# A change to a kernel

A Trainium2 kernel in raw Bass. Each change is traced through the code before it is run; then its result is given, and at the end why.

## The inputs

The reference program's inputs, by name, type and shape:

~~~text
L0_attn_x: float32 [8, 512, 128]
L0_attn_w_attn: float32 [128, 384]
L0_attn_b_attn: float32 [384]
L0_attn_w_proj: float32 [128, 128]
L0_attn_b_proj: float32 [128]
L0_ffn_router_w: float32 [128, 8]
L0_ffn_expert_bias: float32 [8]
L0_ffn_w1: float32 [8, 128, 128]
L0_ffn_w2: float32 [8, 128, 128]
L0_ffn_w3: float32 [8, 128, 128]
L0_ffn_sw1: float32 [128, 128]
L0_ffn_sw2: float32 [128, 128]
L0_ffn_sw3: float32 [128, 128]
~~~

## The kernel

This version passes the check below. Parts that the changes do not touch are left out, as marked.

~~~python
import concourse.bass as bass
from concourse import mybir
from contextlib import ExitStack
F32 = mybir.dt.float32
BF16 = mybir.dt.bfloat16
I32 = mybir.dt.int32
ALU = mybir.AluOpType
ACT = mybir.ActivationFunctionType
AX = mybir.AxisListType.X
B, T, C = 8, 512, 128
H = 16
HD = C // H
P = 128
QT = T // P
NT = B * QT
NE = 8
PARTS = 3
KROWS = PARTS * PARTS * HD
KTAU = KROWS + PARTS
ROWSETS = H * QT
CH = 4
TOP = 8
NJ = NE + 1
HALF = T // 2
TILES = 2 * NJ
LAG = 2
SLACK = -0.1
EARLY = 3
TAU_LATENCY = 8
TRANSPOSED_WAIT = 0.5
RELU = 0.6
BEHIND = 2
NORM = 2
SORT = 13
ROUTE = 19
MASKED = -1e30
EPS = 1e-5
SBANKS = 3
NEWTON = 24
FEW = 3
CLOSE = 3e-6
JOBS = 40
SCALE = 1.0 / float(HD) ** 0.5
class Batch:
    def __init__(self, n):
        self.n, self.pair, self.p = n, n // 2, n % 2
BATCHES = [Batch(n) for n in range(B)]
def tiles_of_transposed(g):
    for j in range(4):
        yield 0, [(j, 0)]
    for j in range(4):
        yield 1, [(j, 1), (j, 3)]
    for j in (0, 2):
        yield 2, [(j, 2), (j + 1, 2)]
class Order:
    PE = dict(up=0.85, down=0.43, transposed=0.22, turn_out=0.9, turn_x1=0.9, logits=1.7, project_x=0.9,
              project_qk=0.85, project_v=1.7, project_y=1.7, turn_gates=0.2, count_short=0.1, turn_tau=0.2)
    DVE = dict(sort=22.5, residual=2.2, sum_out=2.2, scale_x1=1.1, scale_out=1.1, flags=1.2, route=0.1, fix=1.3)
    SCORES_PE, SCORES_DVE = 0.054, 0.13
    SCORES_PE0, SCORES_DVE0 = 0.054, 0.27
    TIMES_V = (0.92, 0.92, 0.43)
    EXPERT_POOL = 1.48
    def __init__(self):
        self.items = []
        self.pe = self.dve = self.pool = self.act = 0.0
        self.relu = [0.0, 0.0]
        self.banks = [0.0] * SBANKS
        self.hidden = []
        self.batch, self.row = None, 0
    def add(self, kind, b, *args):
        if b is None:
            return
        self.items.append((kind, b) + args)
        if kind == "scores":
            keys = args[0] % QT + 1
            self.pe = max(self.pe, self.banks[0]) + self.SCORES_PE * keys + self.SCORES_PE0
            self.dve = max(self.dve, self.pe) + self.SCORES_DVE * keys + self.SCORES_DVE0
            self.banks = self.banks[1:] + [self.dve]
            return
        if kind == "up":
            self.pool = max(self.pool, self.pe + 1.4) + self.EXPERT_POOL
            self.hidden.append(self.pool)
        elif kind == "down":
            self.pe = max(self.pe, self.hidden.pop(0))
        elif kind == "transposed":
            self.pe = max(self.pe, self.relu[0])
            self.act = max(self.act, self.pe + TRANSPOSED_WAIT) + RELU
            self.relu = [self.relu[1], self.act]
        elif kind == "times_v":
            self.pe += self.TIMES_V[args[1]]
        self.pe += self.PE.get(kind, 0.0)
        self.dve += self.DVE.get(kind, 0.0)
    def scores_of(self, b):
        self.batch, self.row = b, 0
    def scores(self, n=1):
        for _ in range(n):
            if self.batch and self.row < ROWSETS:
                self.add("scores", self.batch, self.row)
                self.row += 1
                if self.row == ROWSETS:
                    self.add("sort", self.batch)
    def fill(self):
        ready = max(self.pe, self.relu[0]) + SLACK
        while self.batch and self.row < ROWSETS and self.banks[0] <= ready:
            self.scores()
            ready = max(self.pe, self.relu[0]) + SLACK
def schedule():
    def known(n):
        return BATCHES[n] if 0 <= n < B else None
    order = Order()
    add = order.add
    def project(b):
        yield add("project_x", b)
        yield add("project_qk", b, 0)
        yield add("project_qk", b, 1)
        yield add("project_v", b)
        add("second_parts", b)
        yield add("store_parts", b)
    def choose(b):
        yield add("turn_x1", b)
        yield None
        yield add("logits", b)
        yield None
        yield add("route", b, 0)
        add("route", b, 1)
        yield add("softmax", b)
        yield None
        for step in range(2, ROUTE):
            yield add("route", b, step)
        yield add("turn_gates", b)
    def experts(b):
        for j in range(TILES + LAG):
            if j < TILES:
                add("up", b, j)
            if j >= LAG:
                add("down", b, j - LAG)
            yield
# ... lines 138 to 155 left out
    for s in range(-1, B + 2):
# ... lines 157 to 159 left out
            expert = experts(o)
        if o and s < B:
            while order.pe < order.dve - EARLY and next(expert, True) is None:
                pass
        add("count_short", b)
        order.pe = max(order.pe, order.dve)
        add("residual", f)
        add("flags", b)
        next(expert, None)
        add("fix", b)
        order.pe = max(order.pe, order.dve)
        add("turn_tau", b)
        add("scale_x1", f)
        tau_sent = order.pe + TAU_LATENCY
        for _ in expert:
            order.fill()
        add("pad_v", b)
        add("load_residual", b)
        add("bias_residual", b)
        while b and c and order.pe < tau_sent and order.row < ROWSETS:
            order.scores()
        order.fill()
        add("copy_out", o)
        chosen, projected = choose(f), project(p)
        if s == B - 1:
            add("turn_out", o)
            add("sum_out", o)
            expert = experts(f)
            for n, _ in enumerate(attention(b)):
                if n == 30:
                    add("scale_out", o)
                next(chosen, None)
                if next(chosen, True):
                    next(expert, None)
        else:
            for n, _ in enumerate(attention(b)):
                order.fill()
# ... lines 197 to 215 left out
def program(nc, x, w_attn, b_attn, w_proj, b_proj, router_w, expert_bias, w1, w2, w3, sw1, sw2, sw3, out):
    q_parts = nc.dram_tensor("q_parts", (B, PARTS, C, T), BF16).ap()
    k_parts = nc.dram_tensor("k_parts", (B, PARTS, C, T), BF16).ap()
    gates_dram = nc.dram_tensor("gates_t", (NT * NE, P), F32).ap()
    ctx = ExitStack()
    with ctx:
        def sb(name, shape, dt=F32):
            return ctx.enter_context(nc.sbuf_tensor(name, shape, dt))
        def ps(name):
            return ctx.enter_context(nc.psum_tensor(name, [P, T], F32))
        def sem(name):
            return ctx.enter_context(nc.semaphore(name))
# ... lines 228 to 235 left out
        minus_half = sb("minus_half", [P, QT])
# ... lines 237 to 256 left out
        top = sb("top", [P, ROWSETS, CH, TOP])
# ... lines 258 to 273 left out
        fix_over2 = sb("fix_over2", [P, T], BF16)
        fix_open = sb("fix_open", [P, 1], BF16)
        open_i = sb("open_i", [1, 1], I32)
        tau_t = sb("tau_t", [ROWSETS, P])
        tau_rest = sb("tau_rest", [ROWSETS, P])
        tau_parts = sb("tau_parts", [ROWSETS, PARTS, P], BF16)
        y_sb = sb("y_sb", [P, T])
        x_res = sb("x_res", [P, QT, C])
        summed = sb("summed", [P, QT, C])
        stats = sb("stats", [P, QT, 6])
        moments = sb("moments", [P, QT, 2])
        shifted = sb("shifted", [P, QT])
        rstd = sb("rstd", [P, QT])
        x1 = [sb(f"x1_{i}", [P, QT, C]) for i in range(3)]
        x1_t = sb("x1_t", [P, T])
        score = sb("score", [P, QT, NE])
        biased = sb("biased", [P, QT, NE])
        equal = sb("equal", [P, QT, NE])
        chosen = [sb(f"chosen{k}", [P, QT, NE]) for k in range(2)]
        most = sb("most", [P, QT])
        gates = sb("gates", [P, QT, NE])
        g_t = sb("g_t", [QT * NE, P])
        gate = [sb(f"gate{i}", [P, QT // 2, NE, P]) for i in range(2)]
        silu = [sb(f"silu{i}", [P, HALF]) for i in range(2)]
        lin = [sb(f"lin{i}", [P, HALF]) for i in range(2)]
        hid = [sb(f"hid{i}", [P, HALF]) for i in range(LAG + 1)]
        o_t = sb("o_t", [P, T])
        f_summed = sb("f_summed", [P, QT, C])
        f_stats = sb("f_stats", [P, QT, 6])
        f_moments = sb("f_moments", [P, QT, 2])
        f_shifted = sb("f_shifted", [P, QT])
        f_rstd = sb("f_rstd", [P, QT])
        s_ps = [ps(f"s_ps{i}") for i in range(SBANKS)]
        t_ps = [ps(f"t_ps{i}") for i in range(2)]
        y_ps = ps("y_ps")
        misc = ps("misc")
        work = ps("work")
        consts = sem("consts")
        rows_of_ones = sem("rows_of_ones")
        v_zeroed = sem("v_zeroed")
        bias_scaled = sem("bias_scaled")
        first_loaded = sem("first_loaded")
        loaded = sem("loaded")
        x_loaded = sem("x_loaded")
# ... lines 318 to 347 left out
        residual_read = sem("residual_read")
        norm_step = sem("norm_step")
        var_shifted = sem("var_shifted")
        rstd_ready = sem("rstd_ready")
        x1_ready = sem("x1_ready")
        x1_turned = sem("x1_turned")
        x1_copied = sem("x1_copied")
        logits_ready = sem("logits_ready")
        route_step = sem("route_step")
        exped = sem("exped")
        gates_turned = sem("gates_turned")
        gates_copied = sem("gates_copied")
        gates_stored = sem("gates_stored")
        gate_loaded = [sem(f"gate_loaded{i}") for i in range(2)]
        up_ready = sem("up_ready")
        up_act = sem("up_act")
        gate_step = sem("gate_step")
        hid_ready = sem("hid_ready")
        down_done = sem("down_done")
        o_copied = sem("o_copied")
        o_turned = sem("o_turned")
        o_read = sem("o_read")
        f_norm_step = sem("f_norm_step")
        f_var_shifted = sem("f_var_shifted")
        f_rstd_ready = sem("f_rstd_ready")
        result_ready = sem("result_ready")
        sent = sem("sent")
        block = ctx.enter_context(nc.Block())
        items = schedule()
        CONSTS = 13
        LATER_LOADS = 11
        def each(eng, parts_of):
            for kind, b, *args in items:
                if kind in parts_of:
                    parts_of[kind](b, *args)
        def banks_of_experts(b):
            if b.n >= B - 2:
                return s_ps[0], s_ps[1], s_ps[2]
            return work, t_ps[0], t_ps[1]
        def flagged_tiles(eng, body):
            listed = eng.value_load(plan_i[0:1, 0:1], min_val=0, max_val=TOP)
            with eng.If(listed):
                with eng.Fori(0, listed) as i:
                    body(eng.value_load(list_i[0:1, bass.ds(i, 1)], min_val=0, max_val=ROWSETS - 1))
                more = eng.value_load(plan_i[0:1, 1:2], min_val=0, max_val=1)
                with eng.If(more):
                    with eng.Fori(0, ROWSETS) as r:
                        flag = eng.value_load(short_i[0:1, bass.ds(r, 1)], min_val=0, max_val=1)
                        with eng.If(flag):
                            body(r)
        def take_turn(eng, sem):
            eng.wait_ge(sem, 1)
            eng.sem_clear(sem)
        @block.sync
        def _(sp):
            def load_x(b):
                sp.dma_start(x_in[:], x[b.n].rearrange("(t p) c -> p t c", p=P)).then_inc(x_loaded, 16)
# ... lines 405 to 413 left out
            for dst, shared, routed in ((wu, sw1, w1), (wv, sw3, w3), (wd, sw2, w2)):
                sp.dma_start(dst[:, 0, :], shared).then_inc(loaded, 16)
                sp.dma_start(dst[:, 1:NJ, :], routed.rearrange("e p n -> p e n")).then_inc(loaded, 16)
            def project_x(b):
                if b.n + 1 < B:
                    sp.wait_ge(pre_ready, 4 * b.n + 1)
                    load_x(BATCHES[b.n + 1])
            def store_parts(b):
                for i in range(PARTS):
                    if i == 0:
                        sp.wait_ge(pre_act, 8 * b.n + 5)
                    elif i == 1:
                        sp.wait_ge(pre_act, 8 * b.n + 8)
                    else:
                        sp.wait_ge(pre_pool, 4 * b.n + 4)
                    for j, dst in enumerate((q_parts, k_parts)):
                        to = bass.AP(dst.tensor, (b.n * PARTS + i) * (C * T), [[T, H], [H * T, HD], [1, T]])
                        sp.dma_start(to, parts[j][:, i, :]).then_inc(stored, 16)
            def load_stacks(b):
# ... lines 433 to 439 left out
                for u in range(PARTS):
                    src = bass.AP(q_parts.tensor, base + u * C * T, [[0, PARTS], [H * T, HD], [1, H * T]])
                    sp.dma_start(q_st[p][24 * u:24 * u + 24, :], src).then_inc(stacks[p], 16)
                src = bass.AP(k_parts.tensor, base, [[0, PARTS], [H * T, PARTS * HD], [1, H * T]])
                sp.dma_start(k_st[p][0:KROWS, :], src).then_inc(stacks[p], 16)
            def turn_tau(b):
                sp.wait_ge(tau_pool, 2 * b.n + 2)
                for i in range(PARTS):
                    sp.dma_start(q_st[b.p][KROWS + i:KROWS + i + 1, :].rearrange("a (r t) -> a r t", t=P),
                                 tau_parts[:, i, :]).then_inc(tau_rows, 16)
            def load_residual(b):
                sp.wait_ge(residual_read, b.n)
                sp.dma_start(x_res[:], x[b.n].rearrange("(t p) c -> p t c", p=P)).then_inc(res_loaded, 16)
            def turn_gates(b):
                sp.wait_ge(gates_copied, b.n + 1)
                rows = QT * NE
                sp.dma_start(gates_dram[b.n * rows:(b.n + 1) * rows, :], g_t[:]).then_inc(gates_stored, 16)
                sp.wait_ge(gates_stored, 16 * b.n + 16)
                sp.wait_ge(hid_ready, TILES * b.n)
                for i in range(2):
                    size = rows // 2 * P
                    src = bass.AP(gates_dram.tensor, (2 * b.n + i) * size, [[0, P], [1, size]])
                    sp.dma_start(gate[i][:].rearrange("p t e n -> p (t e n)"), src).then_inc(gate_loaded[i], 16)
            def scale_out(b):
                sp.wait_ge(result_ready, b.n + 1)
                sp.dma_start(out[b.n].rearrange("(t p) c -> p t c", p=P), f_summed[:]).then_inc(sent, 16)
            each(sp, dict(project_x=project_x, store_parts=store_parts, load_stacks=load_stacks,
                          turn_tau=turn_tau, load_residual=load_residual, turn_gates=turn_gates,
# ... lines 468 to 470 left out
        def _(pool):
            nc.gpsimd.memset(ident[:], 0.0).then_inc(consts, 1)
            pool.wait_ge(consts, 1)
            nc.gpsimd.affine_select(out=ident[:], in_=ident[:], compare_op=ALU.not_equal, fill=1.0,
                                    base=0, pattern=[[-1, P]], channel_multiplier=1).then_inc(consts, 1)
            nc.gpsimd.memset(mask_q[:], 0.0).then_inc(consts, 1)
            nc.gpsimd.memset(restart[:], 1.0).then_inc(consts, 1)
            pool.wait_ge(consts, 4)
            nc.gpsimd.affine_select(out=mask_q[:], in_=mask_q[:], compare_op=ALU.is_ge, fill=MASKED,
                                    base=T - P, pattern=[[-1, 2 * T - P]],
                                    channel_multiplier=1).then_inc(consts, 1)
            nc.gpsimd.memset(restart[:, :, 0:1], 0.0).then_inc(consts, 1)
            nc.gpsimd.tensor_copy(ident16[:], ident[:]).then_inc(consts, 1)
            nc.gpsimd.memset(minus_half[:], -0.5).then_inc(consts, 1)
            nc.gpsimd.memset(ones_col[:], 1.0).then_inc(consts, 1)
            nc.gpsimd.memset(zeros[:], 0.0).then_inc(consts, 1)
            nc.gpsimd.iota(countdown[:], pattern=[[-1, ROWSETS]], base=ROWSETS, channel_multiplier=0,
                           allow_small_or_imprecise_dtypes=True).then_inc(consts, 1)
# ... lines 489 to 494 left out
            def project_qk(b, j):
                pool.wait_ge(pre_act, 8 * b.n + 3 + 2 * j)
                nc.gpsimd.tensor_tensor(rest[j][:], rest[j][:], parts[j][:, 0, :], ALU.subtract
                                        ).then_inc(pre_pool, 1)
            def second_parts(b):
                for j in range(2):
                    pool.wait_ge(pre_act, 8 * b.n + 7 + j)
                    nc.gpsimd.tensor_tensor(parts[j][:, 2, :], rest[j][:], parts[j][:, 1, :], ALU.subtract
                                            ).then_inc(pre_pool, 1)
            def turn_tau(b):
                pool.wait_ge(tau_act, 3 * b.n + 2)
                nc.gpsimd.tensor_tensor(tau_rest[:], tau_t[:], tau_parts[:, 0, :], ALU.subtract).then_inc(tau_pool, 1)
                pool.wait_ge(tau_act, 3 * b.n + 3)
                nc.gpsimd.tensor_tensor(tau_parts[:, 2, :], tau_rest[:], tau_parts[:, 1, :],
                                        ALU.subtract).then_inc(tau_pool, 1)
            def pad_v(b):
                if b.n == 0:
                    pool.wait_ge(v_zeroed, 1)
                    pool.wait_ge(loaded, LATER_LOADS * 16)
                pool.wait_ge(av_done, 12 * b.n)
                pool.wait_ge(pre_act, 8 * b.n + 6)
                for r in range(4):
                    dst = v_pad[:].rearrange("p k (j r) c -> p k j r c", r=4)[:, :, :, r, HD * r:HD * r + HD]
                    src = v_nat[b.n % 3][:].rearrange("p k (j r d) -> p k j r d", r=4, d=HD)[:, :, :, r, :]
                    bias = bias_v[:].rearrange("p (j r d) -> p j r d", r=4, d=HD)[:, :, r, :]
                    bias = bias.unsqueeze(1).broadcast_to([P, QT, 4, HD])
                    last = nc.gpsimd.tensor_tensor(dst, src, bias, ALU.add)
                last.then_inc(v_padded, 1)
            def bias_residual(b):
                pool.wait_ge(res_loaded, 16 * b.n + 16)
                nc.gpsimd.tensor_tensor(x_res[:], x_res[:], bias_y[:].unsqueeze(1).broadcast_to([P, QT, C]),
                                        ALU.add).then_inc(res_biased, 1)
            def mask(b, g, blk):
                pool.wait_ge(p_ready, JOBS * b.n + 10 * g + (4, 8, 10)[blk])
                for kt in ((0,), (1, 3), (2,))[blk]:
                    at = T - P if kt == 3 else 0
                    on_diagonal = p_t[blk][:, :, at:at + P]
                    last = nc.gpsimd.affine_select(out=on_diagonal, in_=on_diagonal, compare_op=ALU.is_ge,
                                                   fill=0.0, base=0, pattern=[[0, 4], [1, P]],
                                                   channel_multiplier=-1)
                last.then_inc(p_masked, 1)
            def one_over_deviation(b, step, moments, shifted, var_shifted, rstd, ready):
                pool.wait_ge(step, NORM * b.n + NORM)
                nc.gpsimd.tensor_scalar(shifted[:], moments[:, :, 1], EPS, None, ALU.add).then_inc(var_shifted, 1)
                pool.wait_ge(var_shifted, b.n + 1)
                nc.gpsimd.tensor_tensor(rstd[:], shifted[:], minus_half[:], ALU.pow).then_inc(ready, 1)
            def residual(b):
                one_over_deviation(b, norm_step, moments, shifted, var_shifted, rstd, rstd_ready)
            def sum_out(b):
                one_over_deviation(b, f_norm_step, f_moments, f_shifted, f_var_shifted, f_rstd, f_rstd_ready)
            def up(b, j):
                half, k, h = j // NJ, j % NJ, hid[j % (LAG + 1)]
                pool.wait_ge(up_act, 2 * TILES * b.n + 2 * j + 2)
                if b.n or j > LAG:
                    pool.wait_ge(down_done, TILES * b.n + j - LAG)
                product = nc.gpsimd.tensor_tensor(h[:], silu[j % 2][:], lin[j % 2][:], ALU.mult)
                if k:
                    product.then_inc(gate_step, 1)
                    pool.wait_ge(gate_step, 2 * NE * b.n + half * NE + k)
                    if k == 1:
                        pool.wait_ge(gate_loaded[half], 16 * b.n + 16)
                    h3 = h[:].rearrange("p (t n) -> p t n", n=P)
                    product = nc.gpsimd.tensor_tensor(h3, h3, gate[half][:, :, k - 1, :], ALU.mult)
                product.then_inc(hid_ready, 1)
            each(pool, dict(project_qk=project_qk, second_parts=second_parts, turn_tau=turn_tau,
                            pad_v=pad_v, bias_residual=bias_residual, mask=mask, residual=residual, sum_out=sum_out, up=up))
        @block.tensor
        def _(pe):
            pe.wait_ge(consts, 2)
            pe.wait_ge(first_loaded, 32)
            pe.sem_inc(s_free, SBANKS)
            pe.sem_inc(fix_done, 1)
            def project_x(b):
                pe.wait_ge(x_loaded, 16 * b.n + 16)
                if b.n:
                    pe.wait_ge(pre_act, 8 * b.n - 2)
                if b.n > 3:
                    pe.wait_ge(o_read, b.n - 3)
                for t in range(QT):
                    last = nc.tensor.transpose(work[:, t * P:(t + 1) * P], x_in[:, t, :], ident[:])
                last.then_inc(pre_ready, 1)
            def project_qk(b, j):
                pe.wait_ge(pre_act, 8 * b.n + 1 + 2 * j)
                nc.tensor.matmul(work[:], w_sb[:, j * C:(j + 1) * C], x_t[:], start=True, stop=True
                                 ).then_inc(pre_ready, 1)
            def project_v(b):
                pe.wait_ge(pre_act, 8 * b.n + 5)
                for t in range(QT):
                    last = nc.tensor.matmul(work[:, t * P:(t + 1) * P], x_t[:, t * P:(t + 1) * P],
                                            w_sb[:, 2 * C:3 * C], start=True, stop=True)
                last.then_inc(pre_ready, 1)
            def scores(b, r):
                p, h, qt = b.p, r // QT, r % QT
                if r == 0:
                    pe.wait_ge(stacks[p], 64 * b.pair + 64)
                    pe.wait_ge(consts, CONSTS)
                    pe.wait_ge(loaded, LATER_LOADS * 16)
                pe.wait_ge(s_free, ROWSETS * b.n + r + 1)
                bank = s_ps[(b.n * ROWSETS + r) % SBANKS]
                w = (qt + 1) * P
                nc.tensor.matmul(bank[:, 0:w], q_st[p][0:KROWS, h * T + qt * P:h * T + qt * P + P],
                                 k_st[p][0:KROWS, h * T:h * T + w], start=True, stop=False)
                nc.tensor.matmul(bank[:, w - P:w], ident16[:], mask_q[:, T - P:T], start=False, stop=True
                                 ).then_inc(s_ready, 1)
            def count_short(b):
                pe.wait_ge(tau_ready, b.n + 1)
                pe.wait_ge(residual_read, b.n)
                nc.tensor.matmul(misc[0:1, 0:ROWSETS], ones_col[:], short[:], start=True, stop=True
                                 ).then_inc(short_counted, 1)
            def fix(b):
                pe.wait_ge(flags_ready, b.n + 1)
                def scores_to_fix(r):
                    p = b.p
                    take_turn(pe, fix_done)
                    pe.wait_ge(y_copied, b.n)
                    nc.tensor.matmul(misc[:], q_st[p][0:KROWS, bass.ds(r * P, P)],
                                     k_st[p][0:KROWS, bass.ds(r // QT * T, T)], start=True, stop=False)
                    nc.tensor.matmul(misc[:], ident16[:], mask_q[:, bass.ds((QT - 1 - r % QT) * P, T)],
                                     start=False, stop=True).then_inc(fix_scores, 1)
                    take_turn(pe, fix_tried)
                    nc.tensor.matmul(y_ps[0:1, 0:1], fix_open[:], ones_col[:], start=True, stop=True
                                     ).then_inc(fix_counted, 1)
                flagged_tiles(pe, scores_to_fix)
            def turn_tau(b):
                pe.wait_ge(tau_final, b.n + 1)
                nc.tensor.transpose(misc[0:ROWSETS, 0:P], neg_tau[:], ident[:]).then_inc(tau_turned, 1)
# ... lines 621 to 636 left out
            def times_v(b, g, blk):
                pe.wait_ge(p_masked, 12 * b.n + 3 * g + blk + 1)
                if g == 0 and blk == 0:
                    pe.wait_ge(v_padded, b.n + 1)
                    pe.wait_ge(y_copied, b.n)
                for kt in ((0,), (1, 3), (2,))[blk]:
                    w, at = T - kt * P, 3 * P if kt == 3 else 0
                    for j in range(4):
                        last = nc.tensor.matmul(y_ps[32 * j:32 * j + 32, kt * P:T], v_pad[:, kt, 4 * j + g, :],
                                                p_t[blk][:, j, at:at + w],
                                                start=(g == 0 and blk == 0), stop=(g == 3 and blk == 2))
                last.then_inc(av_done, 1)
            def project_y(b):
                pe.wait_ge(y_copied, b.n + 1)
                pe.wait_ge(gates_copied, b.n)
                for t in range(QT):
                    last = nc.tensor.matmul(misc[:, t * P:(t + 1) * P], y_sb[:, t * P:(t + 1) * P], wp_sb[:],
                                            start=True, stop=True)
                last.then_inc(y_projected, 1)
            def turn_x1(b):
                pe.wait_ge(x1_ready, b.n + 1)
                if b.n + 1 < B:
                    pe.wait_ge(tau_act, 3 * (b.n + 1) + 2)
                for t in range(QT):
                    last = nc.tensor.transpose(misc[:, t * P:(t + 1) * P], x1[b.n % 3][:, t, :], ident[:])
                last.then_inc(x1_turned, 1)
            def logits(b):
                pe.wait_ge(x1_copied, b.n + 1)
                for t in range(QT):
                    last = nc.tensor.matmul(misc[:, t * NE:(t + 1) * NE], x1_t[:, t * P:(t + 1) * P], rw[:],
                                            start=True, stop=True)
                last.then_inc(logits_ready, 1)
            def turn_gates(b):
                pe.wait_ge(route_step, ROUTE * b.n + ROUTE)
                nc.tensor.transpose(misc[0:QT * NE, 0:P], gates[:].rearrange("p t e -> p (t e)"), ident[:]
                                    ).then_inc(gates_turned, 1)
            def up(b, j):
                half, k = j // NJ, j % NJ
                if j == 0 and b.n >= B - 2:
                    pe.wait_ge(s_free, ROWSETS * B + SBANKS)
                elif j == 0:
                    pe.wait_ge(o_read, b.n)
                    if b.n + 3 < B:
                        pe.wait_ge(pre_act, 8 * (b.n + 3) + 6)
                if j > 1:
                    pe.wait_ge(up_act, 2 * TILES * b.n + 2 * j - 2)
                bank = banks_of_experts(b)[j % 2]
                xs = x1_t[:, half * HALF:(half + 1) * HALF]
                nc.tensor.matmul(bank[:, 0:HALF], wu[:, k, :], xs, start=True, stop=True)
                nc.tensor.matmul(bank[:, HALF:T], wv[:, k, :], xs, start=True, stop=True).then_inc(up_ready, 1)
            def down(b, j):
                half, k = j // NJ, j % NJ
                pe.wait_ge(hid_ready, TILES * b.n + j + 1)
                if j == 0:
                    pe.wait_ge(o_copied, b.n)
                *_, o_ps = banks_of_experts(b)
                nc.tensor.matmul(o_ps[:, half * HALF:(half + 1) * HALF], wd[:, k, :], hid[j % (LAG + 1)][:],
                                 start=k == 0, stop=k == NJ - 1).then_inc(down_done, 1)
            def turn_out(b):
                pe.wait_ge(o_copied, b.n + 1)
                pe.wait_ge(o_read, b.n)
                for t in range(QT):
                    last = nc.tensor.transpose(work[:, t * P:(t + 1) * P], o_t[:, t * P:(t + 1) * P], ident[:])
                last.then_inc(o_turned, 1)
# ... lines 701 to 705 left out
        def _(act):
            act.wait_ge(first_loaded, 32)
            nc.scalar.mul(bias_qk[:, 0:1], bias_qk[:, 0:1], SCALE).then_inc(bias_scaled, 1)
            act.wait_ge(bias_scaled, 1)
            def project_x(b):
                act.wait_ge(pre_ready, 4 * b.n + 1)
                nc.scalar.copy(x_t[:], work[:]).then_inc(pre_act, 1)
            def project_qk(b, j):
                act.wait_ge(pre_ready, 4 * b.n + 2 + j)
                if j == 0:
                    act.wait_ge(stored, 96 * b.n)
                scale = SCALE if j == 0 else 1.0
                for dst in (rest[j][:], parts[j][:, 0, :]):
                    nc.scalar.activation(dst, work[:], ACT.Identity, bias=bias_qk[:, j:j + 1], scale=scale
                                         ).then_inc(pre_act, 1)
            def project_v(b):
                act.wait_ge(pre_ready, 4 * b.n + 4)
                if b.n > 2:
                    act.wait_ge(v_padded, b.n - 2)
                nc.scalar.copy(v_nat[b.n % 3][:].rearrange("p t c -> p (t c)"), work[:]).then_inc(pre_act, 1)
            def second_parts(b):
                for j in range(2):
                    act.wait_ge(pre_pool, 4 * b.n + j + 1)
                    nc.scalar.copy(parts[j][:, 1, :], rest[j][:]).then_inc(pre_act, 1)
            def turn_tau(b):
                act.wait_ge(tau_turned, b.n + 1)
                act.wait_ge(tau_pool, 2 * b.n)
                nc.scalar.copy(tau_t[:], misc[0:ROWSETS, 0:P]).then_inc(tau_act, 1)
                act.wait_ge(tau_rows, 48 * b.n)
                nc.scalar.copy(tau_parts[:, 0, :], misc[0:ROWSETS, 0:P]).then_inc(tau_act, 1)
                act.wait_ge(tau_pool, 2 * b.n + 1)
                nc.scalar.copy(tau_parts[:, 1, :], tau_rest[:]).then_inc(tau_act, 1)
            def transposed(b, n, g, blk, tiles):
                if b.n or g:
                    act.wait_ge(av_done, 12 * b.n + 3 * g + blk - 2)
                act.wait_ge(t_ready, JOBS * b.n + n + 1)
                j = tiles[0][0]
                if blk == 2:
                    dst, src = p_t[2][:, j:j + 2, :], t_ps[n % 2][:].rearrange("p (a n) -> p a n", a=2)
                else:
                    dst, src = p_t[blk][:, j, :], t_ps[n % 2][:]
                nc.scalar.activation(dst, src, ACT.Relu).then_inc(p_ready, 1)
            def copy_y(b):
                act.wait_ge(av_done, 12 * b.n + 12)
                act.wait_ge(y_projected, b.n)
                nc.scalar.copy(y_sb[:], y_ps[:]).then_inc(y_copied, 1)
            def turn_x1(b):
                act.wait_ge(x1_turned, b.n + 1)
                act.wait_ge(up_ready, TILES * b.n)
                nc.scalar.copy(x1_t[:], misc[:]).then_inc(x1_copied, 1)
            def softmax(b):
                act.wait_ge(route_step, ROUTE * b.n + 2)
                nc.scalar.activation(score[:], score[:], ACT.Exp).then_inc(exped, 1)
            def turn_gates(b):
                act.wait_ge(gates_turned, b.n + 1)
                act.wait_ge(gates_stored, 16 * b.n)
                nc.scalar.copy(g_t[:], misc[0:QT * NE, 0:P]).then_inc(gates_copied, 1)
            def up(b, j):
                act.wait_ge(up_ready, TILES * b.n + j + 1)
                if b.n or j > 1:
                    act.wait_ge(hid_ready, TILES * b.n + j - 1)
                bank = banks_of_experts(b)[j % 2]
                nc.scalar.activation(silu[j % 2][:], bank[:, 0:HALF], ACT.Silu).then_inc(up_act, 1)
                nc.scalar.copy(lin[j % 2][:], bank[:, HALF:T]).then_inc(up_act, 1)
            def copy_out(b):
                *_, o_ps = banks_of_experts(b)
                act.wait_ge(down_done, TILES * b.n + TILES)
                act.wait_ge(o_turned, b.n)
                nc.scalar.copy(o_t[:], o_ps[:]).then_inc(o_copied, 1)
            each(act, dict(project_x=project_x, project_qk=project_qk, project_v=project_v,
                           second_parts=second_parts, turn_tau=turn_tau, transposed=transposed,
                           copy_y=copy_y, turn_x1=turn_x1, softmax=softmax, turn_gates=turn_gates, up=up,
                           copy_out=copy_out))
        @block.vector
        def _(dve):
            for i in range(2):
                nc.vector.memset(k_st[i][64:96, :], 1.0).then_inc(rows_of_ones, 1)
            nc.vector.memset(v_pad[:], 0.0).then_inc(v_zeroed, 1)
            dve.wait_ge(consts, CONSTS)
            dve.wait_ge(loaded, LATER_LOADS * 16)
            def chain(sem, b, per):
                n = [0]
                def link(ins):
                    n[0] += 1
                    assert n[0] <= per
                    ins.then_inc(sem, 1)
                    dve.wait_ge(sem, per * b.n + n[0])
                return link
            def scores(b, r):
                dve.wait_ge(s_ready, ROWSETS * b.n + r + 1)
                w = (r % QT + 1) * P
                chunks = s_ps[(b.n * ROWSETS + r) % SBANKS][:, 0:w].rearrange("p (n c) -> p c n", c=CH)
                for k in range(CH):
                    last = nc.vector.max(top[:, r, k, :], chunks[:, k, :])
                last.then_inc(s_free, 1)
            def by_rows(ap):
                return ap.rearrange("p (r i) -> p r i", i=2 * TOP)
            def every_row(table):
                return table[:].unsqueeze(1).broadcast_to([P, ROWSETS, 2 * TOP])
            def thresholds(b):
                link = chain(sort_step, b, SORT)
                dve.wait_ge(s_free, ROWSETS * b.n + SBANKS + ROWSETS)
                def exchange(dst, src, size, stride, count):
                    s = src[:, 0:count].rearrange("p (g a s) -> p g a s", a=2, s=stride)
                    d = dst[:, 0:count].rearrange("p (g a s) -> p g a s", a=2, s=stride)
                    nc.vector.tensor_tensor(d[:, :, 0, :], s[:, :, 0, :], s[:, :, 1, :], ALU.max)
                    link(nc.vector.tensor_tensor(d[:, :, 1, :], s[:, :, 0, :], s[:, :, 1, :], ALU.min))
                pairs = top[:].rearrange("p r (m a) i -> p (r m) a i", a=2)
                merged = m_a[:].rearrange("p (g a i) -> p g a i", a=2, i=TOP)
                nc.vector.tensor_tensor(merged[:, :, 0, :], pairs[:, :, 0, :], pairs[:, :, 1, ::-1], ALU.max)
                link(nc.vector.tensor_tensor(merged[:, :, 1, :], pairs[:, :, 0, :], pairs[:, :, 1, ::-1], ALU.min))
                exchange(m_b, m_a, TOP, 4, ROWSETS * CH * TOP)
                exchange(m_a, m_b, TOP, 2, ROWSETS * CH * TOP)
                exchange(m_b, m_a, TOP, 1, ROWSETS * CH * TOP)
# ... lines 820 to 838 left out
                nc.vector.tensor_tensor(short[:], last_kept[:], tau[:], ALU.is_gt).then_inc(tau_ready, 1)
            def flags(b):
                link = chain(flag_step, b, 3)
                dve.wait_ge(short_counted, b.n + 1)
# ... lines 843 to 853 left out
            def newton_step():
                nc.vector.scalar_tensor_tensor(out=fix_over[:], in0=misc[:], scalar=fix_tau[:, 0:1], in1=zeros[:],
                                               op0=ALU.subtract, op1=ALU.max, accum_out=fix_sum[:, 0:1])
                nc.vector.tensor_scalar(fix_over2[:], misc[:], fix_tau[:, 0:1], 0.0,
                                        ALU.is_gt, ALU.add, accum_out=fix_sum[:, 1:2])
                dve.drain()
                nc.vector.reciprocal(fix_sum[:, 1:2], fix_sum[:, 1:2])
                nc.vector.tensor_scalar(fix_sum[:, 0:1], fix_sum[:, 0:1], 1.0, None, ALU.subtract)
                dve.drain()
                nc.vector.scalar_tensor_tensor(out=fix_tau[:], in0=fix_sum[:, 0:1], scalar=fix_sum[:, 1:2],
                                               in1=fix_tau[:], op0=ALU.mult, op1=ALU.add)
                dve.drain()
            def fix(r):
                nc.vector.tensor_copy(fix_tau[:], tau[:, bass.ds(r, 1)])
                take_turn(dve, fix_scores)
# ... lines 869 to 882 left out
            def fix_thresholds(b):
                flagged_tiles(dve, fix)
                nc.vector.tensor_scalar(neg_tau[:], tau[:], -1.0, None, ALU.mult).then_inc(tau_final, 1)
            def normalise_moments(link, total, stats, moments):
                for t in range(QT):
                    last = nc.vector.bn_stats(stats[:, t, :], total[:, t, :])
                link(last)
                for t in range(QT):
                    last = nc.vector.bn_aggr(moments[:, t, :], stats[:, t, :])
                link(last)
            def residual(b):
                dve.wait_ge(y_projected, b.n + 1)
                dve.wait_ge(res_biased, b.n + 1)
                nc.vector.tensor_tensor(summed[:], misc[:].rearrange("p (t c) -> p t c", c=C), x_res[:],
                                        ALU.add).then_inc(residual_read, 1)
                dve.wait_ge(residual_read, b.n + 1)
                normalise_moments(chain(norm_step, b, NORM), summed, stats, moments)
            def scale_x1(b):
                dve.wait_ge(rstd_ready, b.n + 1)
                for t in range(QT):
                    last = nc.vector.tensor_scalar(x1[b.n % 3][:, t, :], summed[:, t, :],
                                                   moments[:, t, 0:1], rstd[:, t:t + 1], ALU.subtract, ALU.mult)
                last.then_inc(x1_ready, 1)
                dve.wait_ge(x1_ready, b.n + 1)
            logits_ps = misc[:, 0:QT * NE].rearrange("p (t e) -> p t e", e=NE)
            def over_experts(ap):
                return ap.unsqueeze(2).broadcast_to([P, QT, NE])
            def over_tiles(ap):
                return ap.unsqueeze(1).broadcast_to([P, QT, NE])
            def route(b, step):
                dve.wait_ge(route_step, ROUTE * b.n + step)
                if step == 0:
                    dve.wait_ge(logits_ready, b.n + 1)
                    ins = nc.vector.tensor_reduce(most[:], logits_ps, AX, ALU.max)
                elif step == 1:
                    ins = nc.vector.tensor_tensor(score[:], logits_ps, over_experts(most[:]), ALU.subtract)
                elif step == 2:
                    dve.wait_ge(exped, b.n + 1)
                    ins = nc.vector.tensor_reduce(most[:], score[:], AX, ALU.add)
                elif step == 3:
                    ins = nc.vector.reciprocal(most[:], most[:])
                elif step == 4:
                    ins = nc.vector.tensor_tensor(score[:], score[:], over_experts(most[:]), ALU.mult)
                elif step == 5:
# ... lines 927 to 933 left out
                elif step in (9, 15):
                    ins = nc.vector.tensor_reduce(most[:], equal[:], AX, ALU.max)
                elif step in (10, 16):
                    ins = nc.vector.tensor_tensor(chosen[step // 16][:], equal[:], over_experts(most[:]),
                                                  ALU.is_equal)
                elif step == 11:
                    ins = nc.vector.scalar_tensor_tensor(out=biased[:], in0=chosen[0][:], scalar=MASKED,
                                                         in1=biased[:], op0=ALU.mult, op1=ALU.add)
                elif step == 17:
                    ins = nc.vector.tensor_tensor(gates[:], chosen[0][:], chosen[1][:], ALU.add)
                else:
                    ins = nc.vector.tensor_tensor(gates[:], gates[:], score[:], ALU.mult)
                ins.then_inc(route_step, 1)
            def sum_out(b):
                dve.wait_ge(o_turned, b.n + 1)
                dve.wait_ge(sent, 16 * b.n)
                nc.vector.tensor_tensor(f_summed[:], work[:].rearrange("p (t c) -> p t c", c=C), x1[b.n % 3][:],
                                        ALU.add).then_inc(o_read, 1)
                dve.wait_ge(o_read, b.n + 1)
                normalise_moments(chain(f_norm_step, b, NORM), f_summed, f_stats, f_moments)
            def scale_out(b):
                dve.wait_ge(f_rstd_ready, b.n + 1)
                for t in range(QT):
                    last = nc.vector.tensor_scalar(f_summed[:, t, :], f_summed[:, t, :], f_moments[:, t, 0:1],
                                                   f_rstd[:, t:t + 1], ALU.subtract, ALU.mult)
                last.then_inc(result_ready, 1)
                dve.wait_ge(result_ready, b.n + 1)
            each(dve, dict(scores=scores, sort=thresholds, flags=flags, fix=fix_thresholds, residual=residual,
                           scale_x1=scale_x1, route=route, sum_out=sum_out,
                           scale_out=scale_out))
_INS = ["L0_attn_x", "L0_attn_w_attn", "L0_attn_b_attn", "L0_attn_w_proj", "L0_attn_b_proj",
        "L0_ffn_router_w", "L0_ffn_expert_bias", "L0_ffn_w1", "L0_ffn_w2", "L0_ffn_w3",
        "L0_ffn_sw1", "L0_ffn_sw2", "L0_ffn_sw3"]
def kernel(**inputs):
    import numpy as _np
    import concourse.bacc as _bacc
    from concourse import mybir as _mybir
    from concourse.bass_utils import run_bass_kernel_spmd as _run
    nc = _bacc.Bacc("TRN2", target_bir_lowering=False, num_devices=1)
    arrays, args = {}, []
    for name in _INS:
        a = _np.ascontiguousarray(inputs[name])
        arrays[f"in_{name}"] = a
        args.append(nc.dram_tensor(f"in_{name}", a.shape, _mybir.dt.from_np(a.dtype), kind="ExternalInput").ap())
    args.append(nc.dram_tensor("out_0", (B, T, C), _mybir.dt.float32, kind="ExternalOutput").ap())
# ... lines 979 to 982 left out
~~~

## The check

Each version is built for the chip and then run in the instruction-level simulator with its race detector on. The run must end, and the outputs must be finite and agree with the reference within bounds. A version can fail by a data race, a semaphore race, a deadlock, NaN or inf, wrong values, a read of memory that it has not written, or a refusal by the build. The simulator fills memory that was never written with NaN and refuses most reads of bytes that still belong to an earlier tile.

## Change 1, to the kernel above

~~~diff
--- before.py
+++ after.py
@@ -55,7 +55,7 @@
 class Order:
     PE = dict(up=0.85, down=0.43, transposed=0.22, turn_out=0.9, turn_x1=0.9, logits=1.7, project_x=0.9,
               project_qk=0.85, project_v=1.7, project_y=1.7, turn_gates=0.2, count_short=0.1, turn_tau=0.2)
-    DVE = dict(sort=22.5, residual=2.2, sum_out=2.2, scale_x1=1.1, scale_out=1.1, flags=1.2, route=0.1, fix=1.3)
+    DVE = dict(sort=22.5, residual=2.2, sum_out=2.2, flags=1.2, route=0.1, fix=1.3)
     SCORES_PE, SCORES_DVE = 0.054, 0.13
     SCORES_PE0, SCORES_DVE0 = 0.054, 0.27
     TIMES_V = (0.92, 0.92, 0.43)
@@ -169,10 +169,10 @@
         add("fix", b)
         order.pe = max(order.pe, order.dve)
         add("turn_tau", b)
-        add("scale_x1", f)
         tau_sent = order.pe + TAU_LATENCY
         for _ in expert:
             order.fill()
+        add("scale_x1", f)
         add("pad_v", b)
         add("load_residual", b)
         add("bias_residual", b)
@@ -283,6 +283,7 @@
         stats = sb("stats", [P, QT, 6])
         moments = sb("moments", [P, QT, 2])
         shifted = sb("shifted", [P, QT])
+        minus_mean = sb("minus_mean", [P, QT])
         rstd = sb("rstd", [P, QT])
         x1 = [sb(f"x1_{i}", [P, QT, C]) for i in range(3)]
         x1_t = sb("x1_t", [P, T])
@@ -302,6 +303,7 @@
         f_stats = sb("f_stats", [P, QT, 6])
         f_moments = sb("f_moments", [P, QT, 2])
         f_shifted = sb("f_shifted", [P, QT])
+        f_minus_mean = sb("f_minus_mean", [P, QT])
         f_rstd = sb("f_rstd", [P, QT])
         s_ps = [ps(f"s_ps{i}") for i in range(SBANKS)]
         t_ps = [ps(f"t_ps{i}") for i in range(2)]
@@ -362,6 +364,7 @@
         up_ready = sem("up_ready")
         up_act = sem("up_act")
         gate_step = sem("gate_step")
+        product_ready = sem("product_ready")
         hid_ready = sem("hid_ready")
         down_done = sem("down_done")
         o_copied = sem("o_copied")
@@ -533,29 +536,39 @@
                                                    fill=0.0, base=0, pattern=[[0, 4], [1, P]],
                                                    channel_multiplier=-1)
                 last.then_inc(p_masked, 1)
-            def one_over_deviation(b, step, moments, shifted, var_shifted, rstd, ready):
+            def one_over_deviation(b, step, moments, shifted, minus_mean, var_shifted, rstd, ready):
                 pool.wait_ge(step, NORM * b.n + NORM)
                 nc.gpsimd.tensor_scalar(shifted[:], moments[:, :, 1], EPS, None, ALU.add).then_inc(var_shifted, 1)
-                pool.wait_ge(var_shifted, b.n + 1)
-                nc.gpsimd.tensor_tensor(rstd[:], shifted[:], minus_half[:], ALU.pow).then_inc(ready, 1)
+                nc.gpsimd.tensor_scalar(minus_mean[:], moments[:, :, 0], -1.0, None, ALU.mult).then_inc(var_shifted, 1)
+                pool.wait_ge(var_shifted, 3 * b.n + 2)
+                nc.gpsimd.tensor_tensor(rstd[:], shifted[:], minus_half[:], ALU.pow).then_inc(var_shifted, 1)
+                pool.wait_ge(var_shifted, 3 * b.n + 3)
+                nc.gpsimd.tensor_tensor(minus_mean[:], minus_mean[:], rstd[:], ALU.mult).then_inc(ready, 1)
             def residual(b):
-                one_over_deviation(b, norm_step, moments, shifted, var_shifted, rstd, rstd_ready)
+                one_over_deviation(b, norm_step, moments, shifted, minus_mean, var_shifted, rstd, rstd_ready)
             def sum_out(b):
-                one_over_deviation(b, f_norm_step, f_moments, f_shifted, f_var_shifted, f_rstd, f_rstd_ready)
+                one_over_deviation(b, f_norm_step, f_moments, f_shifted, f_minus_mean, f_var_shifted, f_rstd,
+                                   f_rstd_ready)
             def up(b, j):
                 half, k, h = j // NJ, j % NJ, hid[j % (LAG + 1)]
-                pool.wait_ge(up_act, 2 * TILES * b.n + 2 * j + 2)
-                if b.n or j > LAG:
-                    pool.wait_ge(down_done, TILES * b.n + j - LAG)
-                product = nc.gpsimd.tensor_tensor(h[:], silu[j % 2][:], lin[j % 2][:], ALU.mult)
+                if b.n < B - 2:
+                    pool.wait_ge(up_act, 2 * TILES * b.n + 2 * j + 2)
+                    if b.n or j > LAG:
+                        pool.wait_ge(down_done, TILES * b.n + j - LAG)
+                    product = nc.gpsimd.tensor_tensor(h[:], silu[j % 2][:], lin[j % 2][:], ALU.mult)
+                    product.then_inc(gate_step if k else hid_ready, 1)
+                    if k:
+                        pool.wait_ge(gate_step, 2 * NE * b.n + half * NE + k)
+                else:
+                    pool.wait_ge(product_ready, TILES * (b.n - (B - 2)) + j + 1)
+                    if k == 0:
+                        pool.wait_ge(hid_ready, TILES * b.n + j)
+                        pool.sem_inc(hid_ready, 1)
                 if k:
-                    product.then_inc(gate_step, 1)
-                    pool.wait_ge(gate_step, 2 * NE * b.n + half * NE + k)
                     if k == 1:
                         pool.wait_ge(gate_loaded[half], 16 * b.n + 16)
                     h3 = h[:].rearrange("p (t n) -> p t n", n=P)
-                    product = nc.gpsimd.tensor_tensor(h3, h3, gate[half][:, :, k - 1, :], ALU.mult)
-                product.then_inc(hid_ready, 1)
+                    nc.gpsimd.tensor_tensor(h3, h3, gate[half][:, :, k - 1, :], ALU.mult).then_inc(hid_ready, 1)
             each(pool, dict(project_qk=project_qk, second_parts=second_parts, turn_tau=turn_tau,
                             pad_v=pad_v, bias_residual=bias_residual, mask=mask, residual=residual, sum_out=sum_out, up=up))
         @block.tensor
@@ -767,6 +780,19 @@
                 bank = banks_of_experts(b)[j % 2]
                 nc.scalar.activation(silu[j % 2][:], bank[:, 0:HALF], ACT.Silu).then_inc(up_act, 1)
                 nc.scalar.copy(lin[j % 2][:], bank[:, HALF:T]).then_inc(up_act, 1)
+            def normalise(dst, src, minus_mean, rstd, ready):
+                for t in range(QT):
+                    last = nc.scalar.activation(dst[:, t, :], src[:, t, :], ACT.Identity,
+                                                bias=minus_mean[:, t:t + 1], scale=rstd[:, t:t + 1])
+                last.then_inc(ready, 1)
+            def scale_x1(b):
+                act.wait_ge(rstd_ready, b.n + 1)
+                if b.n > 2:
+                    act.wait_ge(o_read, b.n - 2)
+                normalise(x1[b.n % 3], summed, minus_mean, rstd, x1_ready)
+            def scale_out(b):
+                act.wait_ge(f_rstd_ready, b.n + 1)
+                normalise(f_summed, f_summed, f_minus_mean, f_rstd, result_ready)
             def copy_out(b):
                 *_, o_ps = banks_of_experts(b)
                 act.wait_ge(down_done, TILES * b.n + TILES)
@@ -774,13 +800,14 @@
                 nc.scalar.copy(o_t[:], o_ps[:]).then_inc(o_copied, 1)
             each(act, dict(project_x=project_x, project_qk=project_qk, project_v=project_v,
                            second_parts=second_parts, turn_tau=turn_tau, transposed=transposed,
-                           copy_y=copy_y, turn_x1=turn_x1, softmax=softmax, turn_gates=turn_gates, up=up,
+                           scale_x1=scale_x1, scale_out=scale_out, copy_y=copy_y, turn_x1=turn_x1, softmax=softmax, turn_gates=turn_gates, up=up,
                            copy_out=copy_out))
         @block.vector
         def _(dve):
             for i in range(2):
                 nc.vector.memset(k_st[i][64:96, :], 1.0).then_inc(rows_of_ones, 1)
             nc.vector.memset(v_pad[:], 0.0).then_inc(v_zeroed, 1)
+            nc.vector.memset(top[:, 0:ROWSETS:QT, CH - 1, :], MASKED)
             dve.wait_ge(consts, CONSTS)
             dve.wait_ge(loaded, LATER_LOADS * 16)
             def chain(sem, b, per):
@@ -794,9 +821,9 @@
             def scores(b, r):
                 dve.wait_ge(s_ready, ROWSETS * b.n + r + 1)
                 w = (r % QT + 1) * P
-                chunks = s_ps[(b.n * ROWSETS + r) % SBANKS][:, 0:w].rearrange("p (n c) -> p c n", c=CH)
-                for k in range(CH):
-                    last = nc.vector.max(top[:, r, k, :], chunks[:, k, :])
+                count = CH if r % QT else CH - 1
+                for k in range(count):
+                    last = nc.vector.max(top[:, r, k, :], s_ps[(b.n * ROWSETS + r) % SBANKS][:, k:w:count])
                 last.then_inc(s_free, 1)
             def by_rows(ap):
                 return ap.rearrange("p (r i) -> p r i", i=2 * TOP)
@@ -893,17 +920,11 @@
             def residual(b):
                 dve.wait_ge(y_projected, b.n + 1)
                 dve.wait_ge(res_biased, b.n + 1)
+                dve.wait_ge(x1_ready, b.n)
                 nc.vector.tensor_tensor(summed[:], misc[:].rearrange("p (t c) -> p t c", c=C), x_res[:],
                                         ALU.add).then_inc(residual_read, 1)
                 dve.wait_ge(residual_read, b.n + 1)
                 normalise_moments(chain(norm_step, b, NORM), summed, stats, moments)
-            def scale_x1(b):
-                dve.wait_ge(rstd_ready, b.n + 1)
-                for t in range(QT):
-                    last = nc.vector.tensor_scalar(x1[b.n % 3][:, t, :], summed[:, t, :],
-                                                   moments[:, t, 0:1], rstd[:, t:t + 1], ALU.subtract, ALU.mult)
-                last.then_inc(x1_ready, 1)
-                dve.wait_ge(x1_ready, b.n + 1)
             logits_ps = misc[:, 0:QT * NE].rearrange("p (t e) -> p t e", e=NE)
             def over_experts(ap):
                 return ap.unsqueeze(2).broadcast_to([P, QT, NE])
@@ -951,16 +972,14 @@
                                         ALU.add).then_inc(o_read, 1)
                 dve.wait_ge(o_read, b.n + 1)
                 normalise_moments(chain(f_norm_step, b, NORM), f_summed, f_stats, f_moments)
-            def scale_out(b):
-                dve.wait_ge(f_rstd_ready, b.n + 1)
-                for t in range(QT):
-                    last = nc.vector.tensor_scalar(f_summed[:, t, :], f_summed[:, t, :], f_moments[:, t, 0:1],
-                                                   f_rstd[:, t:t + 1], ALU.subtract, ALU.mult)
-                last.then_inc(result_ready, 1)
-                dve.wait_ge(result_ready, b.n + 1)
+            def up(b, j):
+                if b.n >= B - 2:
+                    dve.wait_ge(up_act, 2 * TILES * b.n + 2 * j + 2)
+                    dve.wait_ge(down_done, TILES * b.n + j - LAG)
+                    product = nc.vector.tensor_tensor(hid[j % (LAG + 1)][:], silu[j % 2][:], lin[j % 2][:], ALU.mult)
+                    product.then_inc(product_ready, 1)
             each(dve, dict(scores=scores, sort=thresholds, flags=flags, fix=fix_thresholds, residual=residual,
-                           scale_x1=scale_x1, route=route, sum_out=sum_out,
-                           scale_out=scale_out))
+                           route=route, sum_out=sum_out, up=up))
 _INS = ["L0_attn_x", "L0_attn_w_attn", "L0_attn_b_attn", "L0_attn_w_proj", "L0_attn_b_proj",
         "L0_ffn_router_w", "L0_ffn_expert_bias", "L0_ffn_w1", "L0_ffn_w2", "L0_ffn_w3",
         "L0_ffn_sw1", "L0_ffn_sw2", "L0_ffn_sw3"]
~~~

### Trace

1. Hunks in order.
   - `Order.DVE` loses `scale_x1` and `scale_out`.
   - `scale_x1` moves after the expert loop.
   - New `minus_mean` and `f_minus_mean`, `[P, QT]` fp32, and semaphore `product_ready`.
   - Pool's `one_over_deviation` has four instructions and three `var_shifted` counts per batch.
   - Pool `up` forks at `B - 2`.
   - ACT gains `normalise`, `scale_x1`, `scale_out`; DVE loses both.
   - DVE memsets part of `top`, and `scores` uses 3 chunks when `r % QT == 0`.
   - DVE `residual` waits on `x1_ready`; DVE gains `up`, writing `hid` for batches 6 and 7.

2. Pool statistics. Batch 0: two `tensor_scalar` raise `var_shifted` to 2, the wait is 2, `pow` makes 3, the wait is 3, the product raises `ready`. Batch 3 starts at 9, waits 11 and 12. Batch 7 starts at 21, waits 23 and 24. No other increment is outstanding at either wait. `rstd` is complete before the last product, so `ready` covers both operands ACT reads. The in-place product follows its producer through the wait.

3. Can Pool overwrite `rstd` or `minus_mean` while ACT reads them? Batch b+1 needs `norm_step`, which follows DVE `residual(b+1)`, which waits `x1_ready, b.n` with its own number, so all ACT activations of batch b are done. The same line protects `summed`. `moments` has only Pool readers now, finished before `rstd_ready`. For the f set, `sum_out` waits `sent, 16 * b.n`; that DMA follows `result_ready`. Both sets close.

4. ACT operands. `bias=minus_mean[:, t:t + 1], scale=rstd[:, t:t + 1]` are [128,1] fp32 in SBUF. The Trainium skill's ScalarE page allows bias and scale as per-partition pointers. The result x·rstd − mean·rstd is the same normalisation. `last.then_inc` covers the four writes because that queue is strict FIFO, and each slice is read and written by one instruction in the in-place f case. ACT reads `summed` after DVE, through `norm_step`, Pool and `rstd_ready`.

5. `x1` slots. Batch 3 writes slot 0, last read by `sum_out(0)` on DVE, which raises `o_read` to 1; ACT waits `b.n - 2` = 1. Batch 7 waits 5, which is `sum_out(4)`, slot 1. The PE reader `turn_x1(b-3)` is covered because ACT itself waited `x1_turned` earlier. DVE formerly wrote `x1` itself; does `sum_out` now see ACT's write? It waits `o_turned, b.n + 1`; PE raised that after waiting `x1_ready, b.n + 1` in `turn_x1`. Ordered.

6. `misc`. Formerly `x1_ready` came from DVE after `fix`, so it also ordered DVE reads of `misc` before `turn_x1`. Now it proves that `residual` finished. PE however runs `turn_tau(b)` first, waiting `tau_final, b.n + 1`, raised after `flagged_tiles`, and `turn_x1(f)` waits `tau_act, 3 * (b.n + 1) + 2`, the second ACT copy from `misc`. At s = 8 there is no fix batch, and `residual(7)` is covered through `norm_step`. No unordered bank access remains there.

7. Moving `scale_x1`. Its suppliers, Pool `residual(f)` and an earlier `sum_out(f-3)`, precede it in the list; its consumers, `turn_x1(f)` and `residual(f+1)`, follow. At s = 4, f = 3 needs `sum_out(0)`. The placement of `sum_out` for ordinary s is left out; the printed `project_x(4)` wait, `o_read, b.n - 3` = 1, already needs it by then. `scale_out(5)` is added at n = 30, after `sum_out(5)`. Costs dropped from the dict default to 0.0 and only move fillers.

8. DVE `up`, batch 6. j = 0: waits `up_act` 216+2 = 218 and `down_done` 108−2 = 106, which is down 15 of batch 5, the last user of `hid[0]`. j = 3: `down_done` 109, down 0 of batch 6, same slot. j = 17: 123, which is down 14, slot 2. Down j−3 is listed one iteration before up j, so DVE never waits on a later item. ACT's up j needs only tile j−2, also earlier. PE's first up waits `s_free` 515, raised by score items and the initial three; expert tiles do not feed it.

9. Pool side, batch 6. j = 0: `product_ready` 1, `hid_ready` 108, then `sem_inc` to 109. j = 1: `product_ready` 2, gate multiply, 110. j = 9: `hid_ready` must be 117 before the increment, so a sequencer increment cannot overtake the in-flight multiply of j = 8. That matters, since the PSUM page of the Trainium skill says sequencer instructions do not wait for engine completion; here the product belongs to DVE and its completion was waited for. Batch 7 uses 18 + j + 1, consistent. PE's down sees DVE's write through Pool.

10. `silu` and `lin` reuse. ACT up(6, 2) waits `hid_ready` 109: tile 0, whose DVE product precedes it. up(7, 0) waits 125: tile 16 of batch 6. PE up(7, 0) overwrites `s_ps[0]` after down(6, 17) waited `hid_ready` 126, implying ACT finished. For batches below 6, `gate_step` still receives sixteen counts per batch, and k = 0 increments `hid_ready` directly as previously. No wait on `gate_step` remains for 6 and 7. Both DVE inputs start at partition 0, and dtype stays fp32.

11. Score chunks. r = 0: w = 128, count 3, slices `0:128:3`, `1:128:3`, `2:128:3` have 43, 43, 42 elements, together all 128 keys once, each above 8. r = 1: w = 256, four slices of 64, equal to the old split. r = 63: four of 128. Is `top[:, r, 3, :]` filled at r = 0, 4, ..., 60? The memset `top[:, 0:ROWSETS:QT, CH - 1, :]` names exactly those sixteen rows. It carries no increment, but `thresholds` waits on `s_free`, whose increments come from later DVE maxima on the FIFO queue, so completion is implied.

12. Do those values survive eight batches? Printed sort writes go to `m_a` and `m_b`; lines 820 to 838 are left out and not guessed. Are eight MASKED entries safe in the threshold sums? Early causal rows already fed many entries near -1e30, finite in fp32. They also cannot raise a kept maximum. A larger chunk may hide a ninth member more often; the left-out `last_kept` code and the fix path decide that, with `short` still testing kept value against `tau`.

13. Space: two [P, 4] fp32 tensors, 32 data bytes per partition, and one semaphore. Removed DVE self-waits on `x1_ready` and `result_ready` guarded DVE's own outputs; steps 3 and 5 show their replacements.

14. Weighing: no fault is established. The riskiest new access is DVE's write of `hid` scaled by Pool and read by PE; `pool.wait_ge(product_ready, ...)` with the `hid_ready` wait before `sem_inc` closes it. Residual doubt sits in the left-out threshold lines and the uneven strided slices. The forecast is a pass.

Verdict before the run: it passes the check (chance of passing: 86 in 100).

### Result

The version passed the check.

## Why change 1 passed

A near version failed with a semaphore race:

~~~text
SemaphoreRace: Pool (I-1364) increments semaphore 157:hid_ready from 117 to 118 and is not ordered after PE (I-6444)'s wait for it >= 117, which can be met by Pool (I-1362) (incremented it to 117) and also by this update: on hardware the wait may pass after either.
~~~

From that version to this one:

~~~diff
--- before.py
+++ after.py
@@ -563,4 +563,5 @@
                     pool.wait_ge(product_ready, TILES * (b.n - (B - 2)) + j + 1)
                     if k == 0:
+                        pool.wait_ge(hid_ready, TILES * b.n + j)
                         pool.sem_inc(hid_ready, 1)
                 if k:
~~~

The riskiest place is the bare `pool.sem_inc(hid_ready, 1)` for a tile with `k == 0` in batches 6 and 7. For batch 6, tile 9, DVE makes the product, so Pool's increment carries no work of its own. The gate multiply of tile 8 raises `hid_ready` to 117 on completion.

PE's `down(6, 8)` waits for `TILES * b.n + j + 1` = 108 + 9 = 117. Without the added line, tile 9's increment could supply the 117th count while tile 8's multiply is still writing `hid[2]`. Waiting on `product_ready` does not help: DVE's product for tile 9 waits on `down_done` 108 + 9 - 2 = 115, which is down tile 6.

The near version's message names this: counts 117 and 118, and a PE wait for 117 that either update may meet. I-1362 is likely tile 8's multiply and I-1364 tile 9's `sem_inc`. The line `pool.wait_ge(hid_ready, TILES * b.n + j)` demands 117 first, so only the multiply can meet PE's wait.

The deciding rule is the message's: an increment that a wait did not count and that can also meet it must be ordered after that wait or after the increments that the wait counted. The Trainium skill's PSUM page supplies the chip reason, that sequencer instructions wait for earlier ones to be dispatched, not completed. The near version on a chip: not run.

The trace in hindsight. The forecast was right. Step 9 decided it: at tile 9 "`hid_ready` must be 117 before the increment", and 108 + 9 is 117, the value in the message. Steps 6 and 7 place batches by `s`, with "At s = 8 there is no fix batch" and "At s = 4, f = 3", although the lines that bind `f` and `b` are left out. Step 12 left the threshold sums open for the same reason. The pass settles, for the check's inputs, the doubts about the MASKED entries, the larger first chunks and the uneven strided slices.

To carry over. When an engine's product moves to another engine and a bare sequencer increment takes its place in a shared count, check that the earlier engine-attached increment on that semaphore is waited for first, or that the bare one is ordered after the consumer's wait, since a consumer's wait for the lower value could otherwise be met by the bare one.
